# Attention stage: sum of squares for the second RMS norm split between GpSimd and TensorE, with the reduction matmul moved within the step

A Trainium2 kernel in raw Bass, reviewed for correctness before it was run.

## The reference

~~~python
import numpy as np
import jax
import jax.numpy as jnp
def _softmax(x, axis=-1):
    return jax.nn.softmax(x, axis=axis)
def _gelu(x):
    return jax.nn.gelu(x, approximate=True)
def _silu(x):
    return jax.nn.silu(x)
def _sigmoid(x):
    return jax.nn.sigmoid(x)
def _layernorm(x, axis=-1, eps=1e-05):
    m = jnp.mean(x, axis=axis, keepdims=True)
    v = jnp.var(x, axis=axis, keepdims=True)
    return (x - m) / jnp.sqrt(v + eps)
def _scatter_add(tgt, idx, src, axis=0):
    return tgt.at[idx].add(src)
def _segment_sum(src, seg, n):
    return jax.ops.segment_sum(src, seg, n)
kernel_name = 'mk_cond_seq_d4_seqx_r4_1debea'
def setup_inputs(seed: int=0):
    np.random.seed(seed)
    _w = jnp.asarray
    def _rec_inputs():
        import jax
        import jax.numpy as jnp
        _rk = jax.random.key(seed)
        x = -0.0003929 + 0.9999 * jax.random.normal(jax.random.fold_in(_rk, 1), (64, 64, 256), jnp.float32)
        _lenS = 64 - jax.random.randint(jax.random.fold_in(_rk, 7), (64,), 0, max(1, 64 // 4) + 1, jnp.int32)
        _lenS2 = 64 - jax.random.randint(jax.random.fold_in(_rk, 8), (64,), 0, max(1, 64 // 4) + 1, jnp.int32)
        cond_256 = -0.0209273 + 1.04763 * jax.random.normal(jax.random.fold_in(_rk, 11), (64, 64), jnp.float32)
        return (x, cond_256)
    x, cond_256 = _rec_inputs()
    def _L0_cond_setup():
        import jax, jax.numpy as jnp
        import numpy as np
        EPS = 1e-06
        def act_quant(x):
            scale = 127.0 / jnp.clip(jnp.max(jnp.abs(x), axis=-1, keepdims=True), 1e-05, None)
            return jnp.clip(jnp.round(x * scale), -128.0, 127.0) / scale
        def weight_quant(w):
            scale = 1.0 / jnp.clip(jnp.mean(jnp.abs(w)), 1e-05, None)
            return jnp.clip(jnp.round(w * scale), -1.0, 1.0) / scale
        key = jax.random.key(seed)
        k0, k1, k2, k3, k4 = jax.random.split(key, 5)
        B, S, D, FF, C = (4, 1024, 256, 1024, 64)
        return {'x': jax.random.normal(k0, (B, S, D), jnp.float32), 'cond': jax.random.normal(k1, (B, C), jnp.float32), 'norm_w': jax.random.normal(k2, (D, C), jnp.float32) * 0.02, 'up_w': jax.random.normal(k3, (2 * FF, D), jnp.float32) * 0.02, 'down_w': jax.random.normal(k4, (D, FF), jnp.float32) * 0.02}
    _L0_cond_all = _L0_cond_setup()
    _L0_cond_in = {k: v for k, v in _L0_cond_all.items() if k in ('norm_w', 'up_w', 'down_w')}
    del _L0_cond_all
    def _L1_cond_setup():
        import jax, jax.numpy as jnp
        import numpy as np
        from math import sqrt
        D_MODEL = 256
        N_HEADS = 16
        D_T = 64
        D_HID = 4 * D_MODEL
        EPS = 1e-06
        def _rmsnorm(x):
            return x * jax.lax.rsqrt(jnp.mean(x * x, axis=-1, keepdims=True) + EPS)
        def _ada_rmsnorm(x, t, gamma_w, beta_w):
            gamma = (t @ gamma_w.T)[:, None, :]
            beta = (t @ beta_w.T)[:, None, :]
            return gamma * _rmsnorm(x) + beta
        def _attention(x, W_q, W_k, W_v, W_o):
            b, l, dm = x.shape
            d_head = dm // N_HEADS
            scale = sqrt(N_HEADS / dm)
            def split(y):
                return y.reshape(b, l, N_HEADS, d_head).transpose(0, 2, 1, 3)
            q = split(x @ W_q.T)
            k = split(x @ W_k.T)
            v = split(x @ W_v.T)
            attn = jax.nn.softmax(scale * jnp.einsum('bnqd,bnkd->bnqk', q, k), axis=-1)
            o = jnp.einsum('bnqk,bnkd->bnqd', attn, v)
            o = o.transpose(0, 2, 1, 3).reshape(b, l, dm)
            return o @ W_o.T
        def _swiglu(x, gate_w, hidden_w, out_w, out_b):
            return jax.nn.silu(x @ gate_w.T) * (x @ hidden_w.T) @ out_w.T + out_b
        key = jax.random.key(seed)
        ks = jax.random.split(key, 16)
        s = 0.02
        inp = {'x': jax.random.normal(ks[0], (4, 512, D_MODEL), dtype=jnp.float32), 't': jax.random.normal(ks[1], (4, D_T), dtype=jnp.float32), 'attn_gamma_w': jax.random.normal(ks[2], (D_MODEL, D_T), dtype=jnp.float32) * s, 'attn_beta_w': jax.random.normal(ks[3], (D_MODEL, D_T), dtype=jnp.float32) * s, 'W_q': jax.random.normal(ks[4], (D_MODEL, D_MODEL), dtype=jnp.float32) * s, 'W_k': jax.random.normal(ks[5], (D_MODEL, D_MODEL), dtype=jnp.float32) * s, 'W_v': jax.random.normal(ks[6], (D_MODEL, D_MODEL), dtype=jnp.float32) * s, 'W_o': jax.random.normal(ks[7], (D_MODEL, D_MODEL), dtype=jnp.float32) * s, 'attn_alpha_w': jax.random.normal(ks[8], (D_MODEL, D_T), dtype=jnp.float32) * s, 'ffn_gamma_w': jax.random.normal(ks[9], (D_MODEL, D_T), dtype=jnp.float32) * s, 'ffn_beta_w': jax.random.normal(ks[10], (D_MODEL, D_T), dtype=jnp.float32) * s, 'gate_w': jax.random.normal(ks[11], (D_HID, D_MODEL), dtype=jnp.float32) * s, 'hidden_w': jax.random.normal(ks[12], (D_HID, D_MODEL), dtype=jnp.float32) * s, 'out_w': jax.random.normal(ks[13], (D_MODEL, D_HID), dtype=jnp.float32) * s, 'out_b': jnp.zeros((D_MODEL,), dtype=jnp.float32), 'ffn_alpha_w': jax.random.normal(ks[14], (D_MODEL, D_T), dtype=jnp.float32) * s}
        return inp
    _L1_cond_all = _L1_cond_setup()
    _L1_cond_in = {k: v for k, v in _L1_cond_all.items() if k in ('attn_gamma_w', 'attn_beta_w', 'W_q', 'W_k', 'W_v', 'W_o', 'attn_alpha_w', 'ffn_gamma_w', 'ffn_beta_w', 'gate_w', 'hidden_w', 'out_w', 'out_b', 'ffn_alpha_w')}
    del _L1_cond_all
    def _L2_cond_setup():
        import jax, jax.numpy as jnp
        import numpy as np
        DIM = 256
        BN = 128
        H = 64
        DELTA_SCALE = 0.1
        key = jax.random.key(seed)
        ks = jax.random.split(key, 10)
        B, L = (16, 512)
        def init(k, shape, fan_in):
            bound = 1.0 / np.sqrt(fan_in)
            return jax.random.uniform(k, shape, jnp.float32, -bound, bound)
        return {'x': jax.random.normal(ks[0], (B, L, DIM), jnp.float32), 'h_lang': jax.random.normal(ks[1], (B, H), jnp.float32), 'Wd': init(ks[2], (BN, DIM), DIM), 'bd': init(ks[3], (BN,), DIM), 'Wu': init(ks[4], (DIM, BN), BN), 'bu': init(ks[5], (DIM,), BN), 'Wdd': init(ks[6], (BN * DIM, H), H), 'bdd': init(ks[7], (BN * DIM,), H), 'Wdu': init(ks[8], (DIM * BN, H), H), 'bdu': init(ks[9], (DIM * BN,), H)}
    _L2_cond_all = _L2_cond_setup()
    _L2_cond_in = {k: v for k, v in _L2_cond_all.items() if k in ('Wd', 'bd', 'Wu', 'bu', 'Wdd', 'bdd', 'Wdu', 'bdu')}
    del _L2_cond_all
    def _L3_cond_setup():
        import jax, jax.numpy as jnp
        import numpy as np
        EPS = 1e-05
        key = jax.random.key(seed)
        k1, k2, k3, k4 = jax.random.split(key, 4)
        b, t, d, num_con = (8, 1024, 256, 64)
        return {'input': jax.random.normal(k1, (b, t, d), dtype=jnp.float32), 'convInfo': jax.random.normal(k2, (b, num_con), dtype=jnp.float32), 'weight': jnp.ones((d,), dtype=jnp.float32), 'bias': jnp.zeros((d,), dtype=jnp.float32), 'lin_w': jax.random.normal(k3, (d, num_con), dtype=jnp.float32) * (1.0 / np.sqrt(num_con)), 'lin_b': jax.random.normal(k4, (d,), dtype=jnp.float32) * 0.01}
    _L3_cond_all = _L3_cond_setup()
    _L3_cond_in = {k: v for k, v in _L3_cond_all.items() if k in ('weight', 'bias', 'lin_w', 'lin_b')}
    del _L3_cond_all
    return {'x': x, 'cond_256': cond_256, 'L0_cond_norm_w': _L0_cond_in['norm_w'], 'L0_cond_up_w': _L0_cond_in['up_w'], 'L0_cond_down_w': _L0_cond_in['down_w'], 'L1_cond_attn_gamma_w': _L1_cond_in['attn_gamma_w'], 'L1_cond_attn_beta_w': _L1_cond_in['attn_beta_w'], 'L1_cond_W_q': _L1_cond_in['W_q'], 'L1_cond_W_k': _L1_cond_in['W_k'], 'L1_cond_W_v': _L1_cond_in['W_v'], 'L1_cond_W_o': _L1_cond_in['W_o'], 'L1_cond_attn_alpha_w': _L1_cond_in['attn_alpha_w'], 'L1_cond_ffn_gamma_w': _L1_cond_in['ffn_gamma_w'], 'L1_cond_ffn_beta_w': _L1_cond_in['ffn_beta_w'], 'L1_cond_gate_w': _L1_cond_in['gate_w'], 'L1_cond_hidden_w': _L1_cond_in['hidden_w'], 'L1_cond_out_w': _L1_cond_in['out_w'], 'L1_cond_out_b': _L1_cond_in['out_b'], 'L1_cond_ffn_alpha_w': _L1_cond_in['ffn_alpha_w'], 'L2_cond_Wd': _L2_cond_in['Wd'], 'L2_cond_bd': _L2_cond_in['bd'], 'L2_cond_Wu': _L2_cond_in['Wu'], 'L2_cond_bu': _L2_cond_in['bu'], 'L2_cond_Wdd': _L2_cond_in['Wdd'], 'L2_cond_bdd': _L2_cond_in['bdd'], 'L2_cond_Wdu': _L2_cond_in['Wdu'], 'L2_cond_bdu': _L2_cond_in['bdu'], 'L3_cond_weight': _L3_cond_in['weight'], 'L3_cond_bias': _L3_cond_in['bias'], 'L3_cond_lin_w': _L3_cond_in['lin_w'], 'L3_cond_lin_b': _L3_cond_in['lin_b']}
def reference(x, cond_256, L0_cond_norm_w, L0_cond_up_w, L0_cond_down_w, L1_cond_attn_gamma_w, L1_cond_attn_beta_w, L1_cond_W_q, L1_cond_W_k, L1_cond_W_v, L1_cond_W_o, L1_cond_attn_alpha_w, L1_cond_ffn_gamma_w, L1_cond_ffn_beta_w, L1_cond_gate_w, L1_cond_hidden_w, L1_cond_out_w, L1_cond_out_b, L1_cond_ffn_alpha_w, L2_cond_Wd, L2_cond_bd, L2_cond_Wu, L2_cond_bu, L2_cond_Wdd, L2_cond_bdd, L2_cond_Wdu, L2_cond_bdu, L3_cond_weight, L3_cond_bias, L3_cond_lin_w, L3_cond_lin_b):
    import jax
    import jax.numpy as jnp
    def _L0_cond_ref(x, cond, norm_w, up_w, down_w):
        import jax, jax.numpy as jnp
        import numpy as np
        EPS = 1e-06
        def act_quant(x):
            scale = 127.0 / jnp.clip(jnp.max(jnp.abs(x), axis=-1, keepdims=True), 1e-05, None)
            return jnp.clip(jnp.round(x * scale), -128.0, 127.0) / scale
        def weight_quant(w):
            scale = 1.0 / jnp.clip(jnp.mean(jnp.abs(w)), 1e-05, None)
            return jnp.clip(jnp.round(w * scale), -1.0, 1.0) / scale
        scale = cond @ norm_w.T + 1.0
        ms = jnp.mean(x * x, axis=-1, keepdims=True)
        h = x * (scale[:, None, :] * jax.lax.rsqrt(ms + EPS))
        u = h @ up_w.T
        val, gate = jnp.split(u, 2, axis=-1)
        h = val * jax.nn.gelu(gate, approximate=False)
        hq = h + jax.lax.stop_gradient(act_quant(h) - h)
        wq = down_w + jax.lax.stop_gradient(weight_quant(down_w) - down_w)
        y = hq @ wq.T
        return y + x
    def _L1_cond_ref(x, t, attn_gamma_w, attn_beta_w, W_q, W_k, W_v, W_o, attn_alpha_w, ffn_gamma_w, ffn_beta_w, gate_w, hidden_w, out_w, out_b, ffn_alpha_w):
        import jax, jax.numpy as jnp
        import numpy as np
        from math import sqrt
        D_MODEL = 256
        N_HEADS = 16
        D_T = 64
        D_HID = 4 * D_MODEL
        EPS = 1e-06
        def _rmsnorm(x):
            return x * jax.lax.rsqrt(jnp.mean(x * x, axis=-1, keepdims=True) + EPS)
        def _ada_rmsnorm(x, t, gamma_w, beta_w):
            gamma = (t @ gamma_w.T)[:, None, :]
            beta = (t @ beta_w.T)[:, None, :]
            return gamma * _rmsnorm(x) + beta
        def _attention(x, W_q, W_k, W_v, W_o):
            b, l, dm = x.shape
            d_head = dm // N_HEADS
            scale = sqrt(N_HEADS / dm)
            def split(y):
                return y.reshape(b, l, N_HEADS, d_head).transpose(0, 2, 1, 3)
            q = split(x @ W_q.T)
            k = split(x @ W_k.T)
            v = split(x @ W_v.T)
            attn = jax.nn.softmax(scale * jnp.einsum('bnqd,bnkd->bnqk', q, k), axis=-1)
            o = jnp.einsum('bnqk,bnkd->bnqd', attn, v)
            o = o.transpose(0, 2, 1, 3).reshape(b, l, dm)
            return o @ W_o.T
        def _swiglu(x, gate_w, hidden_w, out_w, out_b):
            return jax.nn.silu(x @ gate_w.T) * (x @ hidden_w.T) @ out_w.T + out_b
        a_alpha = (t @ attn_alpha_w.T)[:, None, :]
        x = x + a_alpha * _attention(_ada_rmsnorm(x, t, attn_gamma_w, attn_beta_w), W_q, W_k, W_v, W_o)
        f_alpha = (t @ ffn_alpha_w.T)[:, None, :]
        return x + f_alpha * _swiglu(_ada_rmsnorm(x, t, ffn_gamma_w, ffn_beta_w), gate_w, hidden_w, out_w, out_b)
    def _L2_cond_ref(x, h_lang, Wd, bd, Wu, bu, Wdd, bdd, Wdu, bdu):
        import jax, jax.numpy as jnp
        import numpy as np
        DIM = 256
        BN = 128
        H = 64
        DELTA_SCALE = 0.1
        B, L, D = x.shape
        dWd = ((h_lang @ Wdd.T + bdd) * DELTA_SCALE).reshape(B, BN, D)
        dWu = ((h_lang @ Wdu.T + bdu) * DELTA_SCALE).reshape(B, D, BN)
        Wd_b = Wd + dWd
        Wu_b = Wu + dWu
        down = jax.nn.relu(jnp.einsum('bld,bnd->bln', x, Wd_b) + bd)
        up = jnp.einsum('bln,bdn->bld', down, Wu_b) + bu
        return x + up
    def _L3_cond_ref(input, convInfo, weight, bias, lin_w, lin_b):
        import jax, jax.numpy as jnp
        import numpy as np
        EPS = 1e-05
        mean = jnp.mean(input, axis=-1, keepdims=True)
        var = jnp.mean(jnp.square(input - mean), axis=-1, keepdims=True)
        out = (input - mean) * jax.lax.rsqrt(var + EPS) * weight + bias
        tar_bias = jnp.tanh(convInfo @ lin_w.T + lin_b)[:, None, :]
        out = out + tar_bias
        return out * weight + bias
    x = _L0_cond_ref(x, cond_256, L0_cond_norm_w, L0_cond_up_w, L0_cond_down_w)
    x = _L1_cond_ref(x, cond_256, L1_cond_attn_gamma_w, L1_cond_attn_beta_w, L1_cond_W_q, L1_cond_W_k, L1_cond_W_v, L1_cond_W_o, L1_cond_attn_alpha_w, L1_cond_ffn_gamma_w, L1_cond_ffn_beta_w, L1_cond_gate_w, L1_cond_hidden_w, L1_cond_out_w, L1_cond_out_b, L1_cond_ffn_alpha_w)
    x = _L2_cond_ref(x, cond_256, L2_cond_Wd, L2_cond_bd, L2_cond_Wu, L2_cond_bu, L2_cond_Wdd, L2_cond_bdd, L2_cond_Wdu, L2_cond_bdu)
    x = _L3_cond_ref(x, cond_256, L3_cond_weight, L3_cond_bias, L3_cond_lin_w, L3_cond_lin_b)
    return x
_drawn_inputs = setup_inputs
def setup_inputs(seed=0):
    import zlib
    import numpy as np
    out = dict(_drawn_inputs(seed))
    spreads = {'L1_cond_out_b': (0.0, 2.0), 'L3_cond_weight': (1.0, 0.2), 'L3_cond_bias': (0.0, 0.1)}
    factors = {'L0_cond_norm_w': 8.0,
     'L0_cond_up_w': 2.712,
     'L0_cond_down_w': 2.716,
     'L1_cond_attn_gamma_w': 8.0,
     'L1_cond_attn_beta_w': 8.0,
     'L1_cond_W_q': 8.0,
     'L1_cond_W_k': 8.0,
     'L1_cond_W_v': 8.0,
     'L1_cond_W_o': 8.0,
     'L1_cond_attn_alpha_w': 8.0,
     'L1_cond_ffn_gamma_w': 8.0,
     'L1_cond_ffn_beta_w': 8.0,
     'L1_cond_gate_w': 8.0,
     'L1_cond_hidden_w': 8.0,
     'L1_cond_out_w': 8.0,
     'L1_cond_ffn_alpha_w': 4.144,
     'L2_cond_bd': 189.583,
     'L3_cond_lin_b': 8.0,
     'L2_cond_bu': 64.0}
    for name, (base, spread) in spreads.items():
        noise = np.random.default_rng([zlib.crc32(name.encode()), seed]).standard_normal(out[name].shape)
        drawn = base * np.exp(spread * noise) if base else spread * noise
        out[name] = jnp.asarray(drawn.astype(out[name].dtype))
    for name, factor in factors.items():
        out[name] = (out[name] * factor).astype(out[name].dtype)
    return out
~~~

## The kernel before

This version passed the check below.

Parts that the change does not touch are left out, as marked.

~~~python
from contextlib import ExitStack
import concourse.bass as bass
from concourse import mybir
FP32 = mybir.dt.float32
FP32R = mybir.dt.float32r
BF16 = mybir.dt.bfloat16
ALU = mybir.AluOpType
ACT = mybir.ActivationFunctionType
AX = mybir.AxisListType
P = 128
B, L, D, C = 64, 64, 256, 64
T = B * L
DH = D // P
FF = 1024
FC = FF // P
HEADS, HD = 16, 16
BN = 128
EPS = 1e-6
LN_EPS = 1e-5
ROUND = 1.5 * 2.0 ** 23
NORM, GAMMA1, BETA1, ALPHA1, GAMMA2, BETA2, ALPHA2, TAR = range(8)
NV = 8
# ... lines 23 to 29 left out
RING = 2
GEN_K = C + 2
GEN_N = BN * D // 2
GEN_W = 512
SPLITS = ((0, 0), (0, 1), (1, 0))
# ... lines 35 to 64 left out
def program(nc, io, out, stop=9):
    with ExitStack() as ctx:
        def sb(name, shape, dt=FP32, c=ctx):
            return c.enter_context(nc.sbuf_tensor(name, shape, dt))
        bank = [ctx.enter_context(nc.psum_tensor(f"bank{i}", [P, 512], FP32)) for i in range(8)]
# ... lines 70 to 83 left out
        core["mlp_sems"] = {n: ctx.enter_context(nc.semaphore("m_" + n)) for n in "xn_done h_done h_hi_done h_ready".split()}
        core["att_in"] = core["mlp_in"][:].rearrange("p h t -> p (h t)")[:, 0:DH * GT1].rearrange("p (h t) -> p h t", h=DH)
        core["att_parts"] = [[parts[0][:].rearrange("p h (b c l) -> p h b c l", c=2, l=L)] for parts in core["mlp_parts"]]
        core["att_sems"] = {n: ctx.enter_context(nc.semaphore("att_" + n)) for n in
# ... lines 88 to 96 left out
        adapter_w = nc.dram_tensor("adapter_w", [P, 2 * GEN_N], FP32, kind="Internal").ap()
        core["x_slot"] = sb("x_slot", [P, DH, GT3])
        core["x_slot_done"] = ctx.enter_context(nc.semaphore("x_slot_done"))
        slots = [sb("wd_slots", [P, RING, DH, GB3, BN]),
                 sb("wu_slots", [P, RING, DH, GB3, BN])]
        slot_loaded = [[ctx.enter_context(nc.semaphore(f"{w}_loaded{i}")) for i in range(RING)] for w in ("wd", "wu")]
# ... lines 103 to 107 left out
V_OUTB, V_BD, V_BU, V_LNW, V_LNB, V_LINB, V_EVEN, V_ODD = 0, 2, 3, 5, 7, 9, 11, 12
V_WW, V_ZERO = 13, 15
def prologue(nc, io, core, bank, up, downq):
    NCH = 8
    CH = T // NCH
    UP = 2 * FF // 4
    x, cond, vecs, wscale = core["x"], core["cond"], core["vecs"], core["wscale"]
    with ExitStack() as c:
        def sb(name, shape, dt=FP32):
            return c.enter_context(nc.sbuf_tensor(name, shape, dt))
        def sem(name):
            return c.enter_context(nc.semaphore(name))
# ... lines 120 to 147 left out
        def _(pool):
            nc.gpsimd.memset(core["ones"][:], 1.0).then_inc(pool_done, 1)
            for i in range(NCH):
                pool.wait_ge(squares, i + 1)
                if i >= 2:
                    pool.wait_ge(squares_used, i - 1)
                nc.gpsimd.tensor_tensor(sq_sum[:, i % 2, :], sq[:, i % 2, 0, :], sq[:, i % 2, 1, :], ALU.add).then_inc(squares_summed, 1)
        @block.tensor
        def _(pe):
# ... lines 157 to 164 left out
            for i in range(NCH):
# ... lines 166 to 171 left out
                if i == 5:
                    pe.wait_ge(down_sum, 1)
                    nc.tensor.matmul(bank[3][:, 0:1], core["ones"][:], wscale[:, 0:1], start=True, stop=True).then_inc(down_total, 1)
        @block.scalar
        def _(act):
            for i in range(NCH):
                act.wait_ge(loaded_x[i], 16)
                if i >= 2:
                    act.wait_ge(squares_summed, i - 1)
                nc.scalar.activation(sq[:, i % 2, :, :], x[:, :, i * CH:(i + 1) * CH], ACT.Square).then_inc(squares, 1)
                if i < 4:
                    act.wait_ge(loaded_up[i], 16)
# ... lines 184 to 198 left out
        def _(ve):
# ... lines 200 to 220 left out
            ve.wait_ge(dve, n[0])
            nc.vector.tensor_reduce(wscale[:, 0:1], down_f[:], AX.X, ALU.add, apply_absolute_value=True).then_inc(down_sum, 1)
            ve.wait_ge(down_total, 1)
            chained(nc.vector.tensor_scalar(wscale[:, 1:2], bank[3][:, 0:1], 1.0 / (D * FF), 1e-5, ALU.mult, ALU.max))
# ... lines 225 to 231 left out
def attention_rstd(nc, act, core, t):
    S = core["att_sems"]
# ... lines 234 to 238 left out
def attention_input(nc, pool, core, t, k, part):
# ... lines 240 to 249 left out
    elif part == 1:
        pool.wait_ge(S["xn_done"], 2 * t + 1)
        nc.gpsimd.tensor_tensor(hb, hb, of_batches(GAMMA1), ALU.mult).then_inc(S["xn_done"], 1)
        pool.wait_ge(S["xn_done"], 2 * t + 2)
        nc.gpsimd.tensor_tensor(hb, hb, of_batches(BETA1), ALU.add).then_inc(S["h_done"], 1)
    else:
        pool.wait_ge(S["h_hi_done"], t + 1)
        nc.gpsimd.tensor_tensor(doubled(lo), h[:].rearrange("p h (b l) -> p (h b) l", l=L).unsqueeze(2).to_broadcast([P, DH * GB1, 2, L]),
                                doubled(hi).bitcast(FP32), ALU.subtract).then_inc(S["h_ready"], 1)
def attention_input_high(nc, act, core, t, k):
    S = core["att_sems"]
# ... lines 261 to 263 left out
def layer0(nc, io, core, bank, up, downq):
    N = T // P
    BT = P // L
    x, cond, stat, wscale = core["x"], core["cond"], core["stat"], core["wscale"]
    WCH = W1 // N
    with ExitStack() as c:
        def sb(name, shape, dt=FP32):
            return c.enter_context(nc.sbuf_tensor(name, shape, dt))
        def sem(name):
            return c.enter_context(nc.semaphore(name))
# ... lines 274 to 304 left out
        def _(pool):
            def split_tile(s):
# ... lines 307 to 314 left out
                hold(pool, passed)
                nc.gpsimd.tensor_copy(xs_hi[:, k], xs[:, k]).then_inc(xs_hi_done, 1)
                pool.wait_ge(xs_hi_done, t + 1)
                nc.gpsimd.tensor_tensor(xs_lo[:, k], xs[:, k], xs_hi[:, k].bitcast(FP32), ALU.subtract).then_inc(xs_ready, 1)
            def body(s):
                if s.live(0):
# ... lines 321 to 326 left out
                if s.live(3):
                    k = s.slot(3, 2)
                    pool.wait_ge(sq_done, s.at(3) + 1)
                    wait(pool, ss_ready, s.at(4))
                    nc.gpsimd.tensor_tensor(sq_sum[:, k], sq[:, k, 0], sq[:, k, 1], ALU.add).then_inc(sq_sum_done, 1)
                if s.last(1):
                    attention_input(nc, pool, core, 0, 0, 0)
# ... lines 334 to 338 left out
        def _(pe):
# ... lines 340 to 352 left out
            def body(s):
# ... lines 354 to 364 left out
                if s.live(4):
                    pe.wait_ge(sq_sum_done, s.at(4) + 1)
                    wait(pe, ss_done, s.at(4))
                    nc.tensor.matmul(ss_ps, core["ones"][:], sq_sum[:, s.slot(4, 2), :], start=True, stop=True).then_inc(ss_ready, 1)
                if s.live(2):
                    pe.wait_ge(y_done, s.at(2) + 1)
                    wait(pe, x_done, s.at(2))
                    for d in range(DH):
                        last = nc.tensor.transpose(yt_ps[:, d, :], y[:, d * P:(d + 1) * P], core["ident"][:])
# ... lines 374 to 382 left out
        def _(act):
            def body(s):
# ... lines 385 to 393 left out
                if s.live(3):
                    act.wait_ge(x_done, s.at(3) + 1)
                    wait(act, sq_sum_done, s.at(4))
                    hold(act, passed)
                    nc.scalar.activation(sq[:, s.slot(3, 2)], x[:, :, bass.ds(s.at(3) * P, P)], ACT.Square).then_inc(sq_done, 1)
                for j in range(2):
                    if s.live(0):
# ... lines 401 to 415 left out
                if s.last(1):
                    nc.scalar.preload_act_table_set("natural_log_exp_and_others")
                    act.wait_ge(ss_done, GT1 // P)
                    attention_rstd(nc, act, core, 0)
                if s.last(2):
# ... lines 421 to 423 left out
        def _(ve):
            def body(s):
                if s.live(3):
                    t = s.at(3)
                    ve.wait_ge(yt_ready, t + 1)
                    xt = x[:, :, bass.ds(t * P, P)]
                    nc.vector.tensor_tensor(xt, xt, yt_ps, ALU.add).then_inc(x_done, 1)
                if s.live(1):
                    ve.wait_ge(round_done, s.at(1) + 1)
                    wait(ve, qt_ready, s.at(2))
                    nc.vector.tensor_scalar(q[:, s.slot(1, 2)], rounded[:, s.slot(1, 2)], ROUND, None, ALU.subtract).then_inc(q_done, 1)
                if s.live(0):
# ... lines 436 to 444 left out
                    wait(ve, y_done, s.at(3))
                    nc.vector.tensor_reduce(m[:, 0:1], h[:, k], AX.X, ALU.max, apply_absolute_value=True).then_inc(small_step, 1)
                    ve.wait_ge(small_step, 4 * t + 1)
                    nc.vector.tensor_scalar(m[:, 1:2], m[:, 0:1], 1e-5, 1.0 / 127.0, ALU.max, ALU.mult).then_inc(small_step, 1)
# ... lines 449 to 451 left out
                if s.live(4):
                    ve.wait_ge(ss_ready, s.at(4) + 1)
                    nc.vector.tensor_copy(stat[:, bass.ds(s.at(4) * P, P)], ss_ps).then_inc(ss_done, 1)
            pipeline(ve, N, 4, 4, body)
def store(nc, core, bank, out, stop):
    with ExitStack() as c:
        def sem(name):
            return c.enter_context(nc.semaphore(name))
# ... lines 460 to 465 left out
def mlp_input(nc, pool, core, t, k):
# ... lines 467 to 471 left out
    wait(pool, S["h_ready"], t)
    nc.gpsimd.tensor_tensor(h[:], x[:, :, bass.ds(t * GT3, GT3)], stat[:, bass.ds(t * GT3, GT3)].unsqueeze(1).to_broadcast([P, DH, GT3]),
                            ALU.mult).then_inc(S["xn_done"], 1)
    pool.wait_ge(S["xn_done"], 2 * t + 1)
    nc.gpsimd.tensor_tensor(hb, hb, of_batches(GAMMA2), ALU.mult).then_inc(S["xn_done"], 1)
    pool.wait_ge(S["xn_done"], 2 * t + 2)
    nc.gpsimd.tensor_tensor(hb, hb, of_batches(BETA2), ALU.add).then_inc(S["h_done"], 1)
    pool.wait_ge(S["h_hi_done"], t + 1)
    nc.gpsimd.tensor_tensor(lo[:], h[:], hi[:].bitcast(FP32), ALU.subtract).then_inc(S["h_ready"], 1)
def mlp_input_high(nc, act, core, t, k):
    S = core["mlp_sems"]
    act.wait_ge(S["h_done"], t + 1)
    nc.scalar.activation(core["mlp_parts"][0][k][:], core["mlp_in"][:], ACT.Copy).then_inc(S["h_hi_done"], 1)
def attention(nc, io, core, bank):
    GT = 256
    GB = GT // L
    N = T // GT
    UNITS = 4
    SCALE = (HEADS / D) ** 0.5
    x, cond, stat, vecs, wscale = core["x"], core["cond"], core["stat"], core["vecs"], core["wscale"]
    w1 = core["w1"]
    with ExitStack() as c:
        def sb(name, shape, dt=FP32):
            return c.enter_context(nc.sbuf_tensor(name, shape, dt))
        def sem(name):
            return c.enter_context(nc.semaphore(name))
        for part, name in enumerate(("att_in_hi1", "att_in_lo1")):
            core["att_parts"][part].append(sb(name, [P, DH, GB, 2, L], FP32R))
        h = core["att_parts"]
        qs = sb("q_sb", [P, 2, 2, GT])
        ks = sb("k_sb", [P, 2, 2, GB, 2, L])
        vs = sb("v_sb", [P, 2, GB, D])
        vmask = sb("vmask", [P, 2 * D])
        p = sb("p_sb", [P, UNITS, 512])
        pt = sb("pt_sb", [P, 2, UNITS, 4, P])
        mx, rsum, rec = sb("mx", [P, 2, 8]), sb("rsum", [P, 2, 8]), sb("rec", [P, 2, 8])
        ot = [sb("ot_hi", [P, 2, GT], FP32R), sb("ot_lo", [P, 2, GT], FP32R)]
        ya = sb("y_alpha", [P, DH, GT])
        sq = sb("sq1", [P, DH, GT])
        o_ps = bank[7][:, :].rearrange("p (c t) -> p c t", c=2)
        names = ("q_ready q_done k_ready k_done v_ready v_done "
                 "s_ready max_done sub_done exp_done sum_done rec_done norm_done pt_ready pt_done pv_ready ot_hi_done "
                 "ot_done o_ready ya_done x_done sq_done ss_ready ss_ln_done ss_done mask_loaded").split()
        S = {n: sem("a_" + n) for n in names} | core["att_sems"]
        block = c.enter_context(nc.Block())
        def unit(s, r, back):
            lag = 2 if r >= back else 3
            j = (r - back) % UNITS
            return s.live(lag), s.at(lag) * UNITS + j, j
        def batches(ap):
            return ap.rearrange("p h (b l) -> p h b l", b=GB)
        def of_batches(v, s, lag):
            return cond[:, v, :, bass.ds(s.at(lag) * GB, GB)].unsqueeze(3).to_broadcast([P, DH, GB, L])
        @block.sync
        def _(sp):
            sp.dma_start(vmask[:], io["vmask"]).then_inc(S["mask_loaded"], 16)
        @block.gpsimd
        def _(pool):
            def normalise(s, r):
                live, u, j = unit(s, r, 1)
                if live:
                    pool.wait_ge(S["rec_done"], u + 1)
                    pu = p[:, j, :].rearrange("p (a k) -> p a k", a=8)
                    nc.gpsimd.tensor_tensor(pu, pu, rec[:, j % 2, :].unsqueeze(2).to_broadcast([P, 8, L]),
                                            ALU.mult).then_inc(S["norm_done"], 1)
            def body(s):
                normalise(s, 0)
                make = s.live(0) and not s.first()
                if make:
                    attention_input(nc, pool, core, s.at(0), s.slot(0, 2), 0)
                normalise(s, 1)
                if make:
                    attention_input(nc, pool, core, s.at(0), s.slot(0, 2), 1)
                normalise(s, 2)
                normalise(s, 3)
                if make:
                    wait(pool, S["v_ready"], 2 * s.at(1) if s.live(2) else 0)
                    attention_input(nc, pool, core, s.at(0), s.slot(0, 2), 2)
            pipeline(pool, N, 5, 2, body)
            pool.wait_ge(S["x_done"], 2)
            pool.wait_ge(S["ss_ln_done"], 2)
            pool.wait_ge(S["h_ready"], N)
            mlp_input(nc, pool, core, 0, 0)
        @block.tensor
        def _(pe):
            def project(s, w, ps, out_ready):
                k = s.slot(1, 2)
                for m in range(2):
                    for n, (a, b) in enumerate(SPLITS):
                        for d in range(DH):
                            last = nc.tensor.matmul(ps[:, m * GT:(m + 1) * GT],
                                                    w1[a][:, w + d * D + m * P:w + d * D + (m + 1) * P], h[b][k][:, d, :, 0, :],
                                                    start=n == d == 0, stop=n == 2 and d == DH - 1)
                last.then_inc(S[out_ready], 1)
            def queries(s):
                if s.live(1):
                    pe.wait_ge(S["h_ready"], s.at(1) + 1)
                    wait(pe, S["v_done"], 2 * s.at(2) + 1 if s.live(2) else 0)
                    project(s, W1_Q, bank[5], "q_ready")
            def keys(s):
                if s.live(1):
                    wait(pe, S["v_done"], 2 * s.at(2) + 2 if s.live(2) else 0)
                    project(s, W1_K, bank[6], "k_ready")
            def values(s, half):
                if not s.live(2):
                    return
                k = s.slot(2, 2)
                pe.wait_ge(S["q_done" if half == 0 else "k_done"], s.at(2) + 1)
                for m in range(2):
                    for n, (a, b) in enumerate(SPLITS):
                        for d in range(DH):
                            last = nc.tensor.matmul(bank[5 + half][:, m * D:(m + 1) * D], h[a][k][:, d, 2 * half + m, :, :],
                                                    w1[b][:, W1_V + d * D:W1_V + (d + 1) * D],
                                                    start=n == d == 0, stop=n == 2 and d == DH - 1)
                last.then_inc(S["v_ready"], 1)
            def scores(s, r):
# ... lines 588 to 595 left out
                for pair in range(2):
                    for m in range(2):
                        at = (pair * 2 + m) * P
                        for member in range(2):
                            b = pair * 2 + member
                            last = nc.tensor.matmul(bank[r % 2][L * member:L * (member + 1), at:at + P],
                                                    qs[rows, k, m, b * L:(b + 1) * L],
                                                    ks[rows, k, m, b, :, :], start=True, stop=True)
                last.then_inc(S["s_ready"], 1)
            def transposes(s, r):
                live, u, j = unit(s, r, 3)
                if not live:
                    return
                pe.wait_ge(S["norm_done"], u + 1)
                wait(pe, S["pt_done"], u - 1)
                for n in range(4):
                    last = nc.tensor.transpose(bank[2 + j % 2][:, n * P:(n + 1) * P], p[:, j, n * P:(n + 1) * P], core["ident"][:])
                last.then_inc(S["pt_ready"], 1)
            def weighted_values(s):
                if not s.live(3):
                    return
                k = s.slot(3, 2)
                pe.wait_ge(S["pt_done"], UNITS * s.at(3) + UNITS)
                pe.wait_ge(S["v_done"], 2 * s.at(3) + 2)
                wait(pe, S["ot_done"], s.at(3))
                for pair in range(2):
                    for m in range(2):
                        for member in range(2):
                            b = pair * 2 + member
                            for j in range(UNITS):
                                head = (m * 4 + j) * 32
                                last = nc.tensor.matmul(o_ps[32 * j:32 * j + 32, m, b * L:(b + 1) * L],
                                                        vs[:, k, b, head:head + 32],
                                                        pt[:, k, j, pair * 2 + m, member * L:(member + 1) * L],
                                                        start=True, stop=True)
                last.then_inc(S["pv_ready"], 1)
            def squares(s):
                if s.live(5):
                    pe.wait_ge(S["sq_done"], s.at(5) + 1)
                    pe.wait_ge(S["ya_done"], s.at(5) + 1)
                    for d in range(DH):
                        last = nc.tensor.matmul(bank[4][:, 0:GT], core["ones"][:], sq[:, d, :], start=d == 0, stop=d == DH - 1)
                    last.then_inc(S["ss_ready"], 1)
            def output(s):
                if s.live(4):
                    pe.wait_ge(S["ot_done"], s.at(4) + 1)
                    wait(pe, S["ss_done"], s.at(5) + 1 if s.live(5) else 0)
                    for m in range(DH):
                        for n, (a, b) in enumerate(SPLITS):
                            for d in range(2):
                                last = nc.tensor.matmul(bank[4][:, m * GT:(m + 1) * GT],
                                                        w1[a][:, W1_O + d * D + m * P:W1_O + d * D + (m + 1) * P], ot[b][:, d, :],
                                                        start=n == d == 0, stop=n == 2 and d == 1)
                    last.then_inc(S["o_ready"], 1)
            def body(s):
                squares(s)
                values(s, 0)
                scores(s, 0)
                transposes(s, 0)
                values(s, 1)
                output(s)
                scores(s, 1)
                transposes(s, 1)
                queries(s)
                scores(s, 2)
                transposes(s, 2)
                keys(s)
                scores(s, 3)
                weighted_values(s)
                transposes(s, 3)
            pe.wait_ge(S["mask_loaded"], 16)
            pipeline(pe, N, 5, 2, body)
        @block.scalar
        def _(act):
            nc.scalar.preload_act_table_set("natural_log_exp_and_others")
            def exponentials(s, r):
                if s.live(2):
                    u = s.at(2) * UNITS + r
                    act.wait_ge(S["sub_done"], u + 1)
                    nc.scalar.activation(p[:, r, :], p[:, r, :], ACT.Exp, scale=SCALE).then_inc(S["exp_done"], 1)
            def take_transposed(s, r):
                live, u, j = unit(s, r, 3)
                if live:
                    lag = 2 if r >= 3 else 3
                    act.wait_ge(S["pt_ready"], u + 1)
                    if j == 0:
                        wait(act, S["pv_ready"], s.at(lag) - 1)
                    nc.scalar.activation(pt[:, s.slot(lag, 2), j], bank[2 + j % 2][:, :].rearrange("p (n q) -> p n q", n=4),
                                         ACT.Copy).then_inc(S["pt_done"], 1)
            def body(s):
                k1 = s.slot(1, 2)
                if s.live(4):
                    act.wait_ge(S["pv_ready"], s.at(4) + 1)
                    wait(act, S["o_ready"], s.at(4))
                    nc.scalar.activation(ot[0][:], o_ps, ACT.Copy).then_inc(S["ot_hi_done"], 1)
                if s.live(0) and not s.first():
                    attention_rstd(nc, act, core, s.at(0))
                if s.live(5):
                    st = stat[:, bass.ds(s.at(5) * GT, GT)]
                    act.wait_ge(S["ss_ready"], s.at(5) + 1)
                    hold(act, S["passed"])
                    nc.scalar.activation(st, bank[4][:, 0:GT], ACT.Ln, scale=1.0 / D, bias=wscale[:, 3:4]).then_inc(S["ss_done"], 1)
                    act.wait_ge(S["ss_done"], s.at(5) + 1)
                    hold(act, S["passed"])
                    nc.scalar.activation(st, st, ACT.Exp, scale=-0.5).then_inc(S["ss_ln_done"], 1)
                exponentials(s, 0)
                take_transposed(s, 0)
                exponentials(s, 1)
                take_transposed(s, 1)
                if s.live(1):
                    act.wait_ge(S["q_ready"], s.at(1) + 1)
                    wait(act, S["s_ready"], UNITS * (s.at(1) - 1) if s.live(3) else 0)
                    nc.scalar.activation(qs[:, k1], bank[5][:, :].rearrange("p (c t) -> p c t", c=2), ACT.Copy).then_inc(S["q_done"], 1)
                exponentials(s, 2)
                take_transposed(s, 2)
                if s.live(1):
                    act.wait_ge(S["k_ready"], s.at(1) + 1)
                    for parity in range(2):
                        ins = nc.scalar.activation(ks[:, k1].rearrange("p c b e k -> p (c b) e k")[:, :, parity, :],
                                                   bank[6][:, :].rearrange("p (a k) -> p a k", k=L), ACT.Copy,
                                                   scale=vecs[:, V_EVEN + parity:V_EVEN + parity + 1])
                    ins.then_inc(S["k_done"], 1)
                if s.last(4):
                    act.wait_ge(S["v_ready"], 2 * N)
                    mlp_input_high(nc, act, core, 0, 0)
                if s.live(4):
                    act.wait_ge(S["x_done"], s.at(4) + 1)
                    wait(act, S["ss_ready"], s.at(4))
                    hold(act, S["passed"])
                    nc.scalar.activation(sq[:], x[:, :, bass.ds(s.at(4) * GT, GT)], ACT.Square).then_inc(S["sq_done"], 1)
                exponentials(s, 3)
                take_transposed(s, 3)
                if s.live(0) and not s.first():
                    wait(act, S["v_ready"], 2 * s.at(1) if s.live(2) else 0)
                    attention_input_high(nc, act, core, s.at(0), s.slot(0, 2))
            pipeline(act, N, 5, 2, body)
        @block.vector
        def _(ve):
            def softmax(s, r):
                if s.live(2):
                    u = s.at(2) * UNITS + r
                    sc = bank[r % 2][:, :].rearrange("p (a k) -> p a k", a=8)
                    ve.wait_ge(S["s_ready"], u + 1)
                    wait(ve, S["sub_done"], u - 1)
                    nc.vector.tensor_reduce(mx[:, r % 2, :], sc, AX.X, ALU.max).then_inc(S["max_done"], 1)
                    ve.wait_ge(S["max_done"], u + 1)
                    wait(ve, S["pt_ready"], u - 3 if s.live(3) else 0)
                    nc.vector.tensor_tensor(p[:, r, :].rearrange("p (a k) -> p a k", a=8), sc,
                                            mx[:, r % 2, :].unsqueeze(2).to_broadcast([P, 8, L]),
                                            ALU.subtract).then_inc(S["sub_done"], 1)
                live, u, j = unit(s, r, 1)
                if live:
                    ve.wait_ge(S["exp_done"], u + 1)
                    wait(ve, S["rec_done"], u - 1)
                    nc.vector.tensor_reduce(rsum[:, j % 2, :], p[:, j, :].rearrange("p (a k) -> p a k", a=8), AX.X,
                                            ALU.add).then_inc(S["sum_done"], 1)
                    ve.wait_ge(S["sum_done"], u + 1)
                    wait(ve, S["norm_done"], u - 1)
# ... lines 754 to 761 left out
            def body(s):
                if s.live(4):
                    ve.wait_ge(S["ot_hi_done"], s.at(4) + 1)
                    wait(ve, S["o_ready"], s.at(4))
                    nc.vector.tensor_tensor(ot[1][:], o_ps, ot[0][:].bitcast(FP32), ALU.subtract).then_inc(S["ot_done"], 1)
                softmax(s, 0)
                take_values(s, 0)
# ... lines 769 to 771 left out
                if s.live(4):
                    t = s.at(4)
                    ve.wait_ge(S["o_ready"], t + 1)
                    wait(ve, S["x_done"], t)
                    nc.vector.tensor_tensor(batches(ya[:]), batches(bank[4][:, :].rearrange("p (h t) -> p h t", h=DH)),
                                            of_batches(ALPHA1, s, 4), ALU.mult).then_inc(S["ya_done"], 1)
                    ve.wait_ge(S["ya_done"], t + 1)
                    xt = x[:, :, bass.ds(t * GT, GT)]
                    nc.vector.tensor_tensor(xt, xt, ya[:], ALU.add).then_inc(S["x_done"], 1)
                softmax(s, 3)
            ve.wait_ge(S["mask_loaded"], 16)
            pipeline(ve, N, 5, 2, body)
def swiglu(nc, io, core, bank, adapter_w, slots, slot_loaded):
    GT = 512
    GB = GT // L
    N = T // GT
    x, cond, stat, vecs, w1 = core["x"], core["cond"], core["stat"], core["vecs"], core["w1"]
    with ExitStack() as c:
        def sb(name, shape, dt=FP32):
            return c.enter_context(nc.sbuf_tensor(name, shape, dt))
        def sem(name):
            return c.enter_context(nc.semaphore(name))
# ... lines 794 to 805 left out
        S = {n: sem("m_" + n) for n in names} | core["mlp_sems"]
# ... lines 807 to 839 left out
        def _(pe):
# ... lines 841 to 854 left out
            def out_chunk(s, f, lag):
# ... lines 856 to 858 left out
                if f == 0:
                    wait(pe, S["ya_done"], DH * s.at(lag))
                for m in range(DH):
                    for n, (a, b) in enumerate(SPLITS):
# ... lines 863 to 885 left out
        def _(act):
# ... lines 887 to 904 left out
            pipeline(act, N, 2, 2, body)
            act.wait_ge(S["x_done"], 1)
            nc.scalar.activation(core["x_slot"][:], x[:, :, 0:GT], ACT.Copy).then_inc(core["x_slot_done"], 1)
        @block.vector
        def _(ve):
            ve.wait_ge(S["cond_loaded"], 16)
            nc.vector.tensor_scalar(gen_factors[:], gen_cond[:, 0:B], gen_cond[:, B:B + 1], None, ALU.mult).then_inc(S["factors_ready"], 1)
            def body(s):
                for f in range(FC):
                    if f == 1 and s.live(2):
                        t = s.at(2)
                        ve.wait_ge(S["g_used"], FC * t + FC)
                        wait(ve, S["x_done"], t)
                        for m in range(DH):
                            nc.vector.scalar_tensor_tensor(out=ya[:, m, :].rearrange("p (b l) -> p b l", b=GB),
                                                           in0=bank[4 + m][:, :].rearrange("p (b l) -> p b l", b=GB),
                                                           scalar=vecs[:, V_OUTB + m:V_OUTB + m + 1],
                                                           in1=cond[:, ALPHA2, m, bass.ds(t * GB, GB)].unsqueeze(2).to_broadcast([P, GB, L]),
                                                           op0=ALU.add, op1=ALU.mult).then_inc(S["ya_done"], 1)
                    if s.live(1):
                        u = s.at(1) * FC + f
# ... lines 926 to 933 left out
                    if f == 3 and s.live(2):
                        t = s.at(2)
                        ve.wait_ge(S["ya_done"], 2 * t + 2)
                        xt = x[:, :, bass.ds(t * GT, GT)]
                        nc.vector.tensor_tensor(xt, xt, ya[:], ALU.add).then_inc(S["x_done"], 1)
            pipeline(ve, N, 2, 2, body)
def load_adapter_w(sp, adapter_w, slots, slot_loaded, weight, t, k):
# ... lines 941 to 943 left out
def adapter_and_norm(nc, core, bank, adapter_w, slots, slot_loaded, out):
    N = T // GT3
    x, vecs, cond, wscale = core["x"], core["vecs"], core["cond"], core["wscale"]
    with ExitStack() as c:
        def sb(name, shape, dt=FP32):
            return c.enter_context(nc.sbuf_tensor(name, shape, dt))
# ... lines 950 to 958 left out
        S = {n: c.enter_context(nc.semaphore("a_" + n)) for n in names} | {"xg_done": core["x_slot_done"]}
# ... lines 960 to 972 left out
        def _(act):
            nc.scalar.preload_act_table_set("natural_log_exp_and_others")
            def body(s):
# ... lines 976 to 979 left out
                if s.live(2):
                    t = s.at(2)
                    act.wait_ge(S["xc_done"], DH * (t + 1))
                    wait(act, S["sq_sum_done"], t)
                    nc.scalar.activation(sq[:], xc[:, s.slot(2, 2)], ACT.Square).then_inc(S["sq_done"], 1)
                if s.live(2):
                    t, k = s.at(2), s.slot(2, 2)
# ... lines 987 to 998 left out
        def _(pe):
            def body(s):
                if s.live(1):
                    t, k = s.at(1), s.slot(1, RING)
                    pe.wait_ge(wu_loaded[k], 16 * DH * s.turn(1, RING))
                    pe.wait_ge(S["inner_done"], t + 1)
                    wait(pe, S["x_done"], DH * t)
                    for m in range(DH):
                        for b in range(GB3):
# ... lines 1008 to 1024 left out
                if s.live(2):
                    t = s.at(2)
                    pe.wait_ge(S["sq_sum_done"], t + 1)
                    wait(pe, S["ln_done"], t)
                    nc.tensor.matmul(var_ps[:, :], core["ones"][:], sq_sum[:], start=True, stop=True).then_inc(S["var_ready"], 1)
                if s.live(1):
                    t = s.at(1)
                    pe.wait_ge(S["x_sum_done"], t + 1)
                    wait(pe, S["xc_done"], DH * t)
                    nc.tensor.matmul(mean_ps[:, :], core["ones"][:], x_sum[:], start=True, stop=True).then_inc(S["mean_ready"], 1)
            pipeline(pe, N, 2, RING, body)
        @block.gpsimd
        def _(pool):
            def body(s):
# ... lines 1039 to 1043 left out
                if s.live(2):
                    t = s.at(2)
                    pool.wait_ge(S["sq_done"], t + 1)
                    wait(pool, S["var_ready"], t)
                    nc.gpsimd.tensor_tensor(sq_sum[:], sq[:, 0, :], sq[:, 1, :], ALU.add).then_inc(S["sq_sum_done"], 1)
                if s.live(1):
                    t = s.at(1)
                    pool.wait_ge(S["x_done"], DH * (t + 1))
                    wait(pool, S["mean_ready"], t)
                    nc.gpsimd.tensor_tensor(x_sum[:], x[:, 0, bass.ds(t * GT3, GT3)], x[:, 1, bass.ds(t * GT3, GT3)],
                                            ALU.add).then_inc(S["x_sum_done"], 1)
            pipeline(pool, N, 3, RING, body)
        @block.vector
        def _(ve):
            def body(s):
                if s.live(1):
                    t = s.at(1)
                    for m in range(DH):
                        xt = x[:, m, bass.ds(t * GT3, GT3)]
                        ve.wait_ge(S["up_ready"], t + 1)
                        nc.vector.scalar_tensor_tensor(out=xt, in0=up_ps[m][:, :], scalar=vecs[:, V_BU + m:V_BU + m + 1],
                                                       in1=xt, op0=ALU.add, op1=ALU.add).then_inc(S["x_done"], 1)
                if s.live(3):
                    t, k = s.at(3), s.slot(3, 2)
                    ve.wait_ge(S["norm_done"], t + 1)
                    for m in range(DH):
                        nc.vector.scalar_tensor_tensor(out=x[:, m, bass.ds(t * GT3, GT3)].rearrange("p (b l) -> p b l", b=GB3),
                                                       in0=xc[:, k, m, :].rearrange("p (b l) -> p b l", b=GB3),
                                                       scalar=gain[:, m:m + 1],
                                                       in1=shift[:, m, bass.ds(t * GB3, GB3)].unsqueeze(2).to_broadcast([P, GB3, L]),
                                                       op0=ALU.mult, op1=ALU.add).then_inc(S["out_done"], 1)
                if s.live(0):
                    t = s.at(0)
# ... lines 1077 to 1080 left out
                if s.live(1):
# ... lines 1082 to 1084 left out
                    for m in range(DH):
                        nc.vector.scalar_tensor_tensor(out=xc[:, k, m, :], in0=mean_ps[:, :], scalar=-1.0 / D,
                                                       in1=x[:, m, bass.ds(t * GT3, GT3)], op0=ALU.mult,
                                                       op1=ALU.add).then_inc(S["xc_done"], 1)
            nc.vector.memset(wscale[:, 2:3], LN_EPS).then_inc(S["prep"], 1)
            nc.vector.tensor_tensor(gain[:], vecs[:, V_LNW:V_LNW + DH], vecs[:, V_LNW:V_LNW + DH], ALU.mult).then_inc(S["prep"], 1)
            for m in range(DH):
                lnb, lnw = (vecs[:, v + m:v + m + 1] for v in (V_LNB, V_LNW))
                nc.vector.tensor_scalar(shift[:, m, :], cond[:, TAR, m, :], lnb, lnw, ALU.add, ALU.mult).then_inc(S["prep"], 1)
                ve.wait_ge(S["prep"], 3 + 2 * m)
                nc.vector.tensor_scalar(shift[:, m, :], shift[:, m, :], lnb, None, ALU.add).then_inc(S["prep"], 1)
            ve.wait_ge(S["prep"], 6)
            pipeline(ve, N, 3, RING, body)
def layouts(a):
# ... lines 1099 to 1109 left out
    io = {
# ... lines 1111 to 1118 left out
        "vmask": np.tile(((np.arange(D) // HD) % 2)[None, :] == (np.arange(P) // L)[:, None], (1, 2)).astype(np.float32),
# ... lines 1120 to 1137 left out
def kernel(**inputs):
# ... lines 1139 to 1142 left out
    io = {k: nc.dram_tensor("in_" + k, v.shape, mybir.dt.from_np(v.dtype), kind="ExternalInput").ap() for k, v in arrays.items()}
    out = nc.dram_tensor("out", [P, DH, T], FP32, kind="ExternalOutput").ap()
# ... lines 1145 to 1149 left out
~~~

## The change

The attention stage computes the per-token sum of squares for the next RMS norm by multiplying with a ones matrix. The change adds the two 128-row halves of `sq` on GpSimd into a new `sq_sum` tile, so TensorE needs one fp32 matmul per tile in place of two accumulating ones. A new semaphore `sq_sum_done` carries the handoff and frees `sq` earlier for the next Square. The matmul also moves behind the first scores and transposes of a step, so TensorE does not stall on it at the head of the step.

~~~diff
--- before.py
+++ after.py
@@ -506,13 +506,13 @@
         pt = sb("pt_sb", [P, 2, UNITS, 4, P])
         mx, rsum, rec = sb("mx", [P, 2, 8]), sb("rsum", [P, 2, 8]), sb("rec", [P, 2, 8])
         ot = [sb("ot_hi", [P, 2, GT], FP32R), sb("ot_lo", [P, 2, GT], FP32R)]
         ya = sb("y_alpha", [P, DH, GT])
-        sq = sb("sq1", [P, DH, GT])
+        sq, sq_sum = sb("sq1", [P, DH, GT]), sb("sq1_sum", [P, GT])
         o_ps = bank[7][:, :].rearrange("p (c t) -> p c t", c=2)
         names = ("q_ready q_done k_ready k_done v_ready v_done "
                  "s_ready max_done sub_done exp_done sum_done rec_done norm_done pt_ready pt_done pv_ready ot_hi_done "
-                 "ot_done o_ready ya_done x_done sq_done ss_ready ss_ln_done ss_done mask_loaded").split()
+                 "ot_done o_ready ya_done x_done sq_done sq_sum_done ss_ready ss_ln_done ss_done mask_loaded").split()
         S = {n: sem("a_" + n) for n in names} | core["att_sems"]
         block = c.enter_context(nc.Block())
         def unit(s, r, back):
             lag = 2 if r >= back else 3
@@ -543,8 +543,12 @@
                 if make:
                     attention_input(nc, pool, core, s.at(0), s.slot(0, 2), 1)
                 normalise(s, 2)
                 normalise(s, 3)
+                if s.live(4):
+                    pool.wait_ge(S["sq_done"], s.at(4) + 1)
+                    wait(pool, S["ss_ready"], s.at(4))
+                    nc.gpsimd.tensor_tensor(sq_sum[:], sq[:, 0], sq[:, 1], ALU.add).then_inc(S["sq_sum_done"], 1)
                 if make:
                     wait(pool, S["v_ready"], 2 * s.at(1) if s.live(2) else 0)
                     attention_input(nc, pool, core, s.at(0), s.slot(0, 2), 2)
             pipeline(pool, N, 5, 2, body)
@@ -630,13 +634,11 @@
                                                         start=True, stop=True)
                 last.then_inc(S["pv_ready"], 1)
             def squares(s):
                 if s.live(5):
-                    pe.wait_ge(S["sq_done"], s.at(5) + 1)
+                    pe.wait_ge(S["sq_sum_done"], s.at(5) + 1)
                     pe.wait_ge(S["ya_done"], s.at(5) + 1)
-                    for d in range(DH):
-                        last = nc.tensor.matmul(bank[4][:, 0:GT], core["ones"][:], sq[:, d, :], start=d == 0, stop=d == DH - 1)
-                    last.then_inc(S["ss_ready"], 1)
+                    nc.tensor.matmul(bank[4][:, 0:GT], core["ones"][:], sq_sum[:], start=True, stop=True).then_inc(S["ss_ready"], 1)
             def output(s):
                 if s.live(4):
                     pe.wait_ge(S["ot_done"], s.at(4) + 1)
                     wait(pe, S["ss_done"], s.at(5) + 1 if s.live(5) else 0)
@@ -647,12 +649,12 @@
                                                         w1[a][:, W1_O + d * D + m * P:W1_O + d * D + (m + 1) * P], ot[b][:, d, :],
                                                         start=n == d == 0, stop=n == 2 and d == 1)
                     last.then_inc(S["o_ready"], 1)
             def body(s):
-                squares(s)
                 values(s, 0)
                 scores(s, 0)
                 transposes(s, 0)
+                squares(s)
                 values(s, 1)
                 output(s)
                 scores(s, 1)
                 transposes(s, 1)
@@ -719,9 +721,9 @@
                     act.wait_ge(S["v_ready"], 2 * N)
                     mlp_input_high(nc, act, core, 0, 0)
                 if s.live(4):
                     act.wait_ge(S["x_done"], s.at(4) + 1)
-                    wait(act, S["ss_ready"], s.at(4))
+                    wait(act, S["sq_sum_done"], s.at(4))
                     hold(act, S["passed"])
                     nc.scalar.activation(sq[:], x[:, :, bass.ds(s.at(4) * GT, GT)], ACT.Square).then_inc(S["sq_done"], 1)
                 exponentials(s, 3)
                 take_transposed(s, 3)
~~~

## The check

The check is the build for the chip, then a run in the instruction-level simulator with its race detector on. The run must end, and the outputs must be finite and agree with the reference within bounds. The ways it can end:

A. it passes
B. a data race: two accesses to the same memory (SBUF, PSUM or DRAM) that nothing orders, a PSUM bank conflict among them
C. a semaphore race: a wait that different increments can meet, or an increment or clear that is not ordered with a wait and can change what the wait sees
D. deadlock or hang: instructions wait on each other for ever, whether the build finds the cycle, the simulator stops, or the run times out
E. NaN or inf turns up in an output or on the way
F. wrong values: finite, but they differ from the reference by more than the check allows
G. a read of memory that was never written or still holds another tile's data, or an access out of bounds
H. the build refuses the kernel: no space, an operand or instruction that the hardware rules do not allow, or a check of the builder such as low-precision accumulation
I. the chip stops the program with an error

## The review, before the run

`N = T // GT` is 16. The calls `pipeline(..., N, 5, 2, body)` give steps 0 to 20, where lag k handles tile step − k.

**Buffers**
- `sq`: ACT writes it and Pool now reads it. Pool waits `sq_done >= at(4)+1`; ACT's next Square waits `sq_sum_done >= at(4)`. Read and overwrite are both ordered.
- `sq_sum`: Pool writes it and PE reads it. PE waits `sq_sum_done >= at(5)+1`; Pool waits `ss_ready >= at(4)`, which is the previous tile's matmul. A single buffer suffices.
- Bank 4: `squares` still waits `ya_done >= at(5)+1`, so the previous output has been read. `output` still waits `ss_done >= at(5)+1`, so Ln has read the sums. One `start=True, stop=True` matmul needs no earlier PSUM state.
- Shapes: `sq[:, 0]`, `sq[:, 1]` and `sq_sum` are all [128, 256] fp32 in SBUF, so Pool touches no PSUM. The matmul has 256 columns.
- Numerics: the two halves are added in fp32 before the ones product, as `layer0` already does.
- Space: 1 KiB per partition and one semaphore more. The omitted allocations are not visible, but this is small.

**Moved `squares(s)`, steady state**
- ACT waits for `ss_ready` before `exponentials(s, 0)`, so nothing PE does ahead of `squares(s)` may need later ACT work of the same step.
- `values(s, 0)` needs `q_done` from step s−1.
- `transposes(s, 0)` handles lag 3, j = 1. It needs `norm_done` from Pool's `normalise(s-1, 2)` and `pt_done` from ACT's `take_transposed(s-1, 2)`. The visible dependencies all come from earlier steps.
- Pool's add follows `normalise(s, 3)`, whose reciprocal DVE produces in `softmax(s, 3)`, after `x_done`. ACT's Square itself waits only for that `x_done` and for `sq_sum_done` of the previous tile, added in step s−1, so no cycle appears in the middle steps.

**The drain, least trusted**
- Before the change, Pool's last work inside its pipeline was `normalise(s, 0)` at lag 3, live through step 18. Steps 19 and 20 were empty for Pool. It went straight to `mlp_input(nc, pool, core, 0, 0)`, behind waits for `x_done` 2, `ss_ln_done` 2 and `h_ready` 16.
- ACT relies on that. Its `if s.last(4):` block calls `mlp_input_high(nc, act, core, 0, 0)`, which begins with `act.wait_ge(S["h_done"], t + 1)` on the `mlp_sems` semaphore. For t = 0, only Pool's `mlp_input` after its pipeline raises that to 1.
- `last` is not shown, but it takes a lag like `live` and `at`. In `layer0`, `s.last(1)` runs `attention_rstd`, after the gelu lag has drained. Read as lag 4 on its final tile, `s.last(4)` is step 19. Counting from the end would put this wait amid live softmax units, and the old version would have hung.
- At step 19 the new Pool block is live with `s.at(4)` = 15, so Pool waits `sq_done >= 16`.
- The sixteenth Square is in ACT's step 19, but below the `s.last(4)` block in program order. ACT must first see MLP `h_done >= 1`.
- Pool cannot leave step 19 until ACT squares tile 15. ACT cannot reach that Square until Pool leaves its pipeline and runs `mlp_input`. MLP `h_done` is 0 and `sq_done` is 15, and no other engine increments either.
- PE then stops at step 20 on `sq_sum_done >= 16`, holding 15. DVE has no work that could release them.

Neither wait is conditional on data, so the cycle occurs on every run. No ordering hole was found that would report a race first.

Chances: A 4%, B 2%, C 1%, D 90%, E 0.5%, F 1%, G 0.5%, H 1%, I 0%.

Forecast: D

## The result

The version deadlocked.

~~~text
DeadlockException: Deadlock detected!
simulate(): machine quiescent with 6 timeline(s) still parked — deadlock:
  core 0 I-2335: parked on SemWait { wait: SyncWait { sync_type: semaphore, id: 183, ant_name: Some("a_sq_done"), wait_mode: sem_ge_imm, wait_value: Some(16), wait_reg: None }, receive_overhead_ns: 8 }
  core 0 I-3743: parked on SemWait { wait: SyncWait { sync_type: semaphore, id: 184, ant_name: Some("a_sq_sum_done"), wait_mode: sem_ge_imm, wait_value: Some(16), wait_reg: None }, receive_overhead_ns: 12 }
  core 0 I-4159: parked on SemWait { wait: SyncWait { sync_type: semaphore, id: 101, ant_name: Some("m_h_done"), wait_mode: sem_ge_imm, wait_value: Some(1), wait_reg: None }, receive_overhead_ns: 8 }
  core 0 I-4162: parked on DeviceAcquire { device: Engine { engine: Activation, component: WAIT_STAGE }, role: OTHER, parts: DeviceParts { mask: 65535, mode: 0 } }
  core 0 I-4756: parked on SemWait { wait: SyncWait { sync_type: semaphore, id: 97, ant_name: Some("barrier_Pool_Activation_PE_DVE_SP_release"), wait_mode: sem_ge_imm, wait_value: Some(1), wait_reg: None }, receive_overhead_ns: 11 }
  core 0 I-4758: parked on SemWait { wait: SyncWait { sync_type: semaphore, id: 97, ant_name: Some("barrier_Pool_Activation_PE_DVE_SP_release"), wait_mode: sem_ge_imm, wait_value: Some(1), wait_reg: None }, receive_overhead_ns: 0 }
  Core 0: PL waits for ACT, ACT waits for PL.
  The program has branches, so an instruction said to be still to come may never run.
  Core 0: PL is stuck at I-2335 (EventSemaphore, just before kernel.py:550): a_sq_done (Sem183) is 15 and must be >= 16. ACT I-4163 (Activation, kernel.py:727) would add 1, but comes 2 instructions after I-4159, where ACT is stuck.
  Core 0: ACT is stuck at I-4159 (Activation, kernel.py:484): m_h_done (Sem101) is 0 and must be >= 1. PL I-2344 (TensorTensor, kernel.py:478) would add 1, but comes 5 instructions after I-2335, where PL is stuck; 5 more instructions would add to it.
  Core 0: DVE is stuck at I-4756 (EventSemaphore, just before kernel.py:913): barrier_Pool_Activation_PE_DVE_SP_release (Sem97) is 0 and must be >= 1. PL I-4761 (EventSemaphore, just before kernel.py:473) would add 4, but comes 10 instructions after I-2335, where PL is stuck; 2 more instructions would add to it.
  Core 0: SP is stuck at I-4758 (EventSemaphore, just before kernel.py:813): barrier_Pool_Activation_PE_DVE_SP_release (Sem97) is 0 and must be >= 1. PL I-4761 (EventSemaphore, just before kernel.py:473) would add 4, but comes 10 instructions after I-2335, where PL is stuck; 2 more instructions would add to it.
[cut]
~~~

## The repair

A later version passed the same check. Against the failing version:

~~~diff
--- before.py
+++ after.py
@@ -545,23 +545,24 @@
                 normalise(s, 2)
                 normalise(s, 3)
                 if s.live(4):
                     pool.wait_ge(S["sq_done"], s.at(4) + 1)
                     wait(pool, S["ss_ready"], s.at(4))
                     nc.gpsimd.tensor_tensor(sq_sum[:], sq[:, 0], sq[:, 1], ALU.add).then_inc(S["sq_sum_done"], 1)
                 if make:
                     wait(pool, S["v_ready"], 2 * s.at(1) if s.live(2) else 0)
                     attention_input(nc, pool, core, s.at(0), s.slot(0, 2), 2)
+                if s.last(3):
+                    pool.wait_ge(S["x_done"], 2)
+                    pool.wait_ge(S["ss_ln_done"], 2)
+                    pool.wait_ge(S["h_ready"], N)
+                    mlp_input(nc, pool, core, 0, 0)
             pipeline(pool, N, 5, 2, body)
-            pool.wait_ge(S["x_done"], 2)
-            pool.wait_ge(S["ss_ln_done"], 2)
-            pool.wait_ge(S["h_ready"], N)
-            mlp_input(nc, pool, core, 0, 0)
         @block.tensor
         def _(pe):
             def project(s, w, ps, out_ready):
                 k = s.slot(1, 2)
                 for m in range(2):
                     for n, (a, b) in enumerate(SPLITS):
                         for d in range(DH):
                             last = nc.tensor.matmul(ps[:, m * GT:(m + 1) * GT],
                                                     w1[a][:, w + d * D + m * P:w + d * D + (m + 1) * P], h[b][k][:, d, :, 0, :],
~~~

## Why

**The fault.** The change gives Pool a new wait inside its pipeline body: `pool.wait_ge(S["sq_done"], s.at(4) + 1)` under `if s.live(4):`. Before it, Pool's last work in the body was `normalise(s, 0)` at lag 3. Now the body also blocks at lag 4, and everything placed after `pipeline(pool, N, 5, 2, body)` comes later still.

The pipeline helper is not printed. Counting 16 tiles (T is 4096, GT is 256) with lag k at step minus k, tile 15 is at lag 4 in step 19. The two engines' programs then run as follows.

- **Pool, in code order:** step 19 waits for `sq_done` to reach 16, then does the add. After the pipeline it calls `mlp_input(nc, pool, core, 0, 0)`, whose `BETA2` add raises the MLP `h_done` to 1.
- **ACT, in code order:** in step 19 `if s.last(4):` calls `mlp_input_high`, which begins `act.wait_ge(S["h_done"], t + 1)` with t = 0. Only below that stands the Square of tile 15, which raises `sq_done` to 16.

Pool therefore waits at its earlier instruction for ACT's later one, and ACT waits at its earlier instruction for Pool's later one. Neither wait depends on data.

**The message agrees.**
- Pool is stuck before kernel.py:550, the new add: `a_sq_done (Sem183) is 15 and must be >= 16`. The missing increment is I-4163 at kernel.py:727, the Square, "2 instructions after I-4159, where ACT is stuck".
- ACT is stuck at kernel.py:484, the activation in `mlp_input_high`: `m_h_done (Sem101) is 0 and must be >= 1`. The missing increment is at kernel.py:478, "5 instructions after I-2335, where PL is stuck".

The other entries follow from this cycle. The wait for `a_sq_sum_done` to reach 16 is PE's last `squares`, which needs the sixteenth add. DVE and SP wait at the barrier that Pool releases. I-4162 is held behind ACT's own wait stage.

**The repair.** It moves the three guard waits and `mlp_input` from behind the pipeline into the body, under `if s.last(3):`. By the same count this is step 18, after the add for tile 14. The `BETA2` add now precedes Pool's step 19 wait in program order, so ACT's wait is met and the Square of tile 15 follows.

`mlp_input` also waits for ACT, at `pool.wait_ge(S["h_hi_done"], t + 1)`, so the new place must not close another cycle.
- ACT raises that count in step 19's `mlp_input_high`.
- Before it, ACT needs `ss_ready` at 15. PE produces this in step 19 from `sq_sum_done` at 15, which Pool's step 18 add supplies before entering `mlp_input`.
- ACT's `v_ready` wait for 32 is met by PE's step 17.

The order is free of this cycle, and the repaired version passed the same check. It removes the cause: no wait was weakened, and the three guards move unchanged. The choice of lag matters. The same block under `s.last(4)` would stand behind the blocked wait again (not run).

**Not involved.** The repair leaves `sq_sum`, the single ones matmul, the moved `squares(s)` and ACT's `wait(act, S["sq_sum_done"], s.at(4))` as they were, and they passed. Putting ACT's Square ahead of the `s.last(4)` block should also break this cycle (not run).

**Not settled.** The runs do not show whether the split or the moved matmul gains any time.

## On a chip

The program should hang on a chip too, because the cycle lies in program order and semaphore counts that hold on every run. The Trainium skill's "Debugging Trainium Hangs" lists an unsatisfiable set of semaphore waits as a cause of a hang, and the execute would end in a timeout. No chip run is shown.

## The review in hindsight

The review forecast the deadlock and named the same two waits and counts that the tool reports.

The deciding step was to follow the new consumer past the steady state: "At step 19 the new Pool block is live with `s.at(4)` = 15". It then compared that with ACT's order: "The sixteenth Square is in ACT's step 19, but below the `s.last(4)` block in program order." Noting that Pool's steps 19 and 20 had been empty showed why the old placement of `mlp_input` after the pipeline had worked. Its prediction that PE would stop on `sq_sum_done >= 16` also matches the parked list.

There is one small flaw. In support of its reading of `last`, it said that in `layer0` the block runs "after the gelu lag has drained". The gelu lines are not printed, so that support could not be checked. Its other argument, that counting from the end would have hung the old version, carried the reading without it.

## What to carry to other kernels

When a change gives an engine work at a later pipeline lag, trace the drain steps as well as the steady state. List what that engine does after its pipeline and which engines already wait for that tail. For each new wait, check whether its producer stands, in the producer's own program order, behind a wait for something the new waiter does later. If it does, one repair is to move the tail work, with its guard waits, ahead of the new wait; then check the waits inside the moved work, and that the buffers it touches are free at the new place.
